# Two-layer graph convolution followed by a top-two mixture-of-experts feed-forward block

A Trainium2 kernel in raw Bass, and a series of changes to it. Each change is traced through the code, then its result is given.

The kernel gives each engine its own instruction stream in one block and orders the streams with counted semaphores. In each of two layers the Pool engine gathers source rows for 392 groups of 512 edges from `ytab[l]` into a ring of `MR` slots of `msg`, the vector engine builds the weighted selection `sel`, and the tensor engine's `group` multiplies the two into PSUM and raises `s_part`. The vector engine's `add` puts each product into a 96-column window of `accT` and raises `s_added`. After every four groups the scalar engine copies one 128-node block out of `accT` for the linear map: layer 0 writes the result to `ytab[1]`, and layer 1 goes on to the residual, the normalisation, the router and eight experts. For each expert, `hidden` fills a bank of `psH`, `gelu` writes one of the two halves of `hS`, `project` multiplies that half, and `share` accumulates the weighted result.

## The inputs

The reference program's inputs, by name, type and shape:

~~~text
x: float32 [12500, 256]
src: int32 [200000]
dst: int32 [200000]
edge_weight: float32 [200000]
L0_gnn_W1: float32 [256, 256]
L0_gnn_b1: float32 [256]
L0_gnn_W2: float32 [256, 256]
L0_gnn_b2: float32 [256]
L0_ffn_router_w: float32 [8, 256]
L0_ffn_w1: float32 [8, 256, 256]
L0_ffn_b1: float32 [8, 256]
L0_ffn_w2: float32 [8, 256, 256]
L0_ffn_b2: float32 [8, 256]
~~~

## The kernel

This version passes the check below. Parts that the changes do not touch are left out, as marked.

~~~python
from contextlib import ExitStack
import concourse.bass as bass
from concourse import mybir
F32 = mybir.dt.float32
I32 = mybir.dt.int32
U32 = mybir.dt.uint32
ALU = mybir.AluOpType
ACT = mybir.ActivationFunctionType
AX = mybir.AxisListType
P = 128
N, D, NEDGE, NEXP = 12500, 256, 200000, 8
KD = D // P
NB = -(-N // P)
NP = NB * P
LAST = N - (NB - 1) * P
GE = 512
GT = GE // P
R = 4
MR = 5
NI = 98
NG = NI * R
NT = NG * GT
LO, HI = 16, 6
W = LO * HI
GQ = 98
GC = NG // GQ
FULLC = NEDGE // (GQ * GE)
REST = NEDGE - FULLC * GQ * GE
RESTQ, RESTE = REST // GE, REST % GE
PAD = P
DUMMY = PAD + NP
ACCW = DUMMY + P
DTOP, DNONE = NB + 1, NB
EPS = 1e-5
TINY = 1.2e-38
CH = 24
DT = 2
XS = 7
assert NG * GE >= NEDGE and FULLC == GC - 1 and R * GT == 16 and NI == NB == 2 * XS * (NI // (2 * XS))
def build(nc, x, src, dst, ew, gw1, gb1, gw2, gb2, rw, ew1, eb1, ew2, eb2, out):
    ctx = ExitStack()
    def sb(name, shape, dt=F32):
        return ctx.enter_context(nc.sbuf_tensor(name, shape, dt))
    def pb(name):
        return ctx.enter_context(nc.psum_tensor(name, [P, 512], F32))
    def sem(name):
        return ctx.enter_context(nc.semaphore(name))
    ytab = [nc.dram_tensor(f"ytab{l}", [NP + l * P, D], F32).ap() for l in range(2)]
    gtab = nc.dram_tensor("gtab", [3, NG], F32).ap()
    dtab = nc.dram_tensor("dtab", [2, P], F32).ap()
# ... lines 51 to 53 left out
    def early(words):
        v = accbuf[:, at[0]:at[0] + words]
        at[0] += words
        return v
    GW = GC * GE
    dst_i = early(GW)[0:GQ, :].bitcast(I32).rearrange("q (c e) -> q c e", c=GC)
# ... lines 60 to 68 left out
    hiT = early(NT)
    rows = early(3 * NG)[0:1, :].rearrange("o (t g) -> o t g", t=3)
    ones_row = early(NG)[0:1, :]
    xcum = early(NG + 1)[0:1, :]
    cmax = early(NI)[0:1, :]
    cmax_i = early(NI)[0:1, :].bitcast(I32)
# ... lines 75 to 78 left out
    plain = early(1)[0:1, :]
    mv = early(NB * 2).rearrange("p (b t) -> p b t", t=2)
    degT = early(P)[0:NB, :]
    lnscale = early(NB)
    lnbias = early(NB)
    assert at[0] <= KD * ACCW
    TC = ACCW // LO
    assert R * TC <= 2 * GW
    degw = accbuf[0:LO, 0:R * TC].rearrange("l (r c) -> l r c", r=R)
    srcT = sb("srcT", [P, NT], I32)
    relT = sb("relT", [P, NT])
    ewT = sb("ewT", [P, NT])
    msg = sb("msg", [P, MR * GT, D])
    sel = sb("sel", [P, R * GT, W])
    xin, y1 = msg[:, 0:XS, :], msg[:, XS:2 * XS, :]
    selw = sel[:, :, :].rearrange("p c w -> p (c w)")
    onelo = selw[:, 0:2 * DT * P].rearrange("p (h k n) -> p h k n", h=2, k=DT)
    onehi = selw[:, 2 * DT * P:2 * DT * (P + NB)].rearrange("p (h k n) -> p h k n", h=2, k=DT)
    wlo = selw[:, 0:2 * R * GT * LO].rearrange("p (h k n) -> p h k n", h=2, k=R * GT)
    whi = selw[:, 2 * R * GT * LO:2 * R * GT * (LO + HI)].rearrange("p (h k n) -> p h k n", h=2, k=R * GT)
    xidx = sb("xidx", [P, GT], I32)
    xrel = sb("xrel", [P, GT])
    ident = sb("ident", [P, P])
    iota = sb("iota", [P, P])
    gmin = sb("gmin", [GQ, GC])
# ... lines 104 to 106 left out
    gextra = sb("gextra", [GQ, GC])
    tbase = sb("tbase", [1, NG], I32)
    textra = sb("textra", [1, NG + 1], I32)
    tgeneral = sb("tgeneral", [1, 1], I32)
    tslot = sb("tslot", [1, 5, NI], I32)
# ... lines 112 to 144 left out
    gap = sb("gap", [P, 1])
    th = sb("th", [P, 1])
    wts = sb("wts", [P, 2])
    pick = sb("pick", [P, NEXP])
    comb = [sb(f"comb{u}", [P, NEXP]) for u in range(2)]
    combT = sb("combT", [NEXP, P])
    hS = sb("hS", [P, 2, KD, P])
    part = [pb(f"part{i}") for i in range(2)]
    psG, psT = pb("psG"), pb("psT")
    psH = [pb(f"psH{i}") for i in range(2)]
    psY = [pb(f"psY{i}") for i in range(2)]
    y1banks = [*part, psG, *psH, *psY]
    wide = [*part, *psH, *psY]
    def sums_of(l, n):
        return wide[n % len(wide)] if l == 0 else part[n % 2]
    ps_lin, ps_b2 = psG[:, 0:D], psG[:, D:2 * D]
    ps_tok, ps_lg, ps_comb = psT[:, 0:D], psT[:, D:D + NEXP], psT[0:NEXP, 384:512]
    held = {e: sem(f"held_{n}") for e, n in ((nc.vector, "dve"), (nc.scalar, "act"), (nc.tensor, "pe"), (nc.sync, "sp"), (nc.gpsimd, "pool"))}
    def hold(eng):
        eng.sem_inc(held[eng], 1)
    s_pads = sem("s_pads")
    s_edges = sem("s_edges")
    s_const = sem("s_const")
    s_spare = sem("s_spare")
    s_wts = sem("s_wts")
    s_chain = sem("s_chain")
    s_gout = sem("s_gout")
# ... lines 172 to 188 left out
    s_rwt = sem("s_rwt")
    s_xin = [sem(f"s_xin{i}") for i in range(XS)]
    s_xused = sem("s_xused")
    s_mv = sem("s_mv")
    s_std = sem("s_std")
    s_var = sem("s_var")
    s_dinv = sem("s_dinv")
    s_dtab = sem("s_dtab")
    s_y1 = sem("s_y1")
    s_y1T = sem("s_y1T")
    s_y1C = sem("s_y1C")
    s_y1out = [sem(f"s_y1out{i}") for i in range(XS)]
    s_msg = [sem(f"s_msg{r}") for r in range(MR)]
    s_sel = sem("s_sel")
    s_part = sem("s_part")
    s_added = sem("s_added")
    s_xfree = [sem(f"s_xfree{l}") for l in range(2)]
    s_xidx = [sem(f"s_xidx{l}") for l in range(2)]
    s_xmsg = [sem(f"s_xmsg{l}") for l in range(2)]
    s_xsel = [sem(f"s_xsel{l}") for l in range(2)]
    s_xpart = [sem(f"s_xpart{l}") for l in range(2)]
    s_xdone = [sem(f"s_xdone{l}") for l in range(2)]
    s_agg = [sem(f"s_agg{l}") for l in range(2)]
    s_lin = [sem(f"s_lin{l}") for l in range(2)]
    s_linD = [sem(f"s_linD{l}") for l in range(2)]
    s_y2 = sem("s_y2")
    s_y2T = sem("s_y2T")
    s_y2C = sem("s_y2C")
    s_y2out = sem("s_y2out")
    s_xl = [sem(f"s_xl{u}") for u in range(2)]
# ... lines 219 to 226 left out
    s_gap = sem("s_gap")
    s_th = sem("s_th")
    s_comb = sem("s_comb")
    s_combT = sem("s_combT")
    s_combC = sem("s_combC")
    s_b2 = sem("s_b2")
    s_bias = sem("s_bias")
    s_h = sem("s_h")
    s_gelu = sem("s_gelu")
    s_y = sem("s_y")
    s_yadd = sem("s_yadd")
    s_out = sem("s_out")
    block = ctx.enter_context(nc.Block())
    def words(eng, ap, n, low, high, why="they were worked out of node numbers below N, within these bounds"):
        _, v = nc.values_load_multi_w_load_instructions(ap, engines=[eng.engine], min_val=low, max_val=high,
                                                        skip_runtime_bounds_check_because=why)
        return v[0:n]
    def general(eng):
        return words(eng, tgeneral[0:1, 0:1], 1, 0, 1)[0]
    def bases_at(eng, at_row):
        return words(eng, tbase[0:1, bass.ds(at_row * R, R)], R, PAD - (W - LO), DUMMY - LO)
    C1, E1, C2, E2, ROW = range(5)
    def slot_word(eng, t, k):
        low, high = {C1: (PAD, DUMMY), E1: (0, NB + 1), C2: (PAD, DUMMY), E2: (0, NB + 1), ROW: (0, N - P)}[t]
        return words(eng, tslot[0:1, t, k - 1:k], 1, low, high)[0]
    class Slot:
        def __init__(self, k, u, pair=None, col=None, entry=None, row=None):
            self.k, self.u, self.pair = k, u, (k + u) // 2 if pair is None else pair
            self.col, self.entry, self.row = col, entry, row
    def late(eng, l, body):
        def places(n):
            if isinstance(n, int) and n == 0 and l == 1:
                return dict(col=PAD + N - P, entry=DTOP, row=N - P)
            c = n * -P + (NB - 1) * P
            return dict(col=c + PAD, entry=n * -1 + (NB - 1), row=c)
        for n in range(2):
            body(Slot(NI + 1 + n, (NI + 1 + n) % 2, **places(n)))
        with eng.Fori(1, NB // 2) as j:
            for u in range(2):
                body(Slot(j * 2 + (NI + 1 + u), (NI + 1 + u) % 2, pair=j + (NI // 2 + 1), **places(j * 2 + u)))
    def wait(eng, s, count):
        if not isinstance(count, int):
            eng.wait_ge(s, count)
        elif count > 0:
            eng.wait_ge(s, count)
    def stand(eng, slot):
        if not isinstance(slot.k, int):
            hold(eng)
    NTR = 4 * GC
    @block.sync
    def _(sp):
# ... lines 278 to 290 left out
        def load_x(turn, j, k, n):
            sp.wait_ge(s_xused, (j + turn * (NB // XS)) * XS + k + 1)
            hold(sp)
            sp.dma_start(xin[0:n, k, :], x[bass.ds(j * (XS * P) + k * P, n), :]).then_inc(s_xin[k], 16)
        def store_y1(j, k):
            sp.wait_ge(s_y1, j * XS + k + 1)
            hold(sp)
            sp.dma_start(ytab[0][bass.ds(j * (XS * P) + k * P, P), :], y1[:, k, :]).then_inc(s_y1out[k], 16)
        with sp.Fori(0, NB // XS - 1) as j:
# ... lines 300 to 305 left out
        def turn(j, rows_of_last):
            for k in range(XS):
                store_y1(j - 1, k)
            for k in range(XS):
                sp.wait_ge(s_y1out[k], j * 16)
                hold(sp)
                load_x(1, j, k, P if k < XS - 1 else rows_of_last)
# ... lines 313 to 317 left out
        def further(l):
            with sp.Fori(0, NG) as g:
                sp.wait_ge(s_xfree[l], g + 1)
                hold(sp)
                sp.dma_start(xidx[:, :], srcT[:, bass.ds(g * GT, GT)]).then_inc(s_xidx[l], 16)
        def store_y2(s):
            sp.wait_ge(s_y2, s.k)
            wait(sp, s_y2out, s.k * 16 - 16)
            stand(sp, s)
            sp.dma_start(ytab[1][bass.ds(s.col - PAD, P), :], yS[s.u][:, :]).then_inc(s_y2out, 16)
        def load_x2(s):
            wait(sp, s_x2, s.k - 2)
            stand(sp, s)
            sp.dma_start(xS[s.u][:, :], x[bass.ds(s.row, P), :]).then_inc(s_xl[s.u], 16)
        def store_out(s):
            sp.wait_ge(s_yadd, s.k * NEXP)
            wait(sp, s_out, s.k * 16 - 16)
            stand(sp, s)
            sp.dma_start(out[bass.ds(s.row, P), :], res[s.u][:, :]).then_inc(s_out, 16)
        def both(s):
            load_x2(s)
            store_out(s)
# ... lines 340 to 342 left out
        with sp.If(general(sp) > 0):
            further(0)
            late(sp, 0, store_y2)
            sp.wait_ge(s_y2out, (NI + NB) * 16)
            sp.wait_ge(s_y2C, NI + NB)
        sp.wait_ge(s_y2out, NI * 16)
        sp.wait_ge(s_y2C, NI)
        slots = {}
        for k in range(1, NI + 3):
# ... lines 352 to 362 left out
    def _(pool):
        pool.memset(ident[:, :], 0.0).then_inc(s_const, 1)
        pool.iota(iota[:, :], [[1, P]], base=0, channel_multiplier=0, allow_small_or_imprecise_dtypes=True).then_inc(s_const, 1)
        pool.wait_ge(s_const, 2)
        pool.affine_select(out=ident[:, :], in_=ident[:, :], compare_op=ALU.not_equal, fill=1.0, base=0,
                           pattern=[[-1, P]], channel_multiplier=1).then_inc(s_const, 1)
        pool.wait_ge(s_digits, 1)
        with pool.If(general(pool) > 0):
            with pool.Fori(0, NT // (2 * DT)) as j:
                for h in range(2):
                    pool.wait_ge(s_hieq, j * 2 + h + 1)
                    hold(pool)
                    pool.tensor_tensor(onehi[:, h, :, :], onehi[:, h, :, :],
                                       ewT[:, bass.ds((j * 2 + h) * DT, DT)].unsqueeze(2).broadcast_to([P, DT, NB]), ALU.mult)\
                        .then_inc(s_onehi, 1)
        with pool.Else():
            with pool.Fori(0, NI // 2) as j:
                for h in range(2):
                    pool.wait_ge(s_wheq, j * 2 + h + 1)
                    hold(pool)
                    pool.tensor_tensor(whi[:, h, :, :], whi[:, h, :, :],
                                       ewT[:, bass.ds((j * 2 + h) * R * GT, R * GT)].unsqueeze(2).broadcast_to([P, R * GT, HI]),
                                       ALU.mult).then_inc(s_whi, 1)
        for l in range(2):
            if l == 0:
                for k in range(XS):
                    pool.wait_ge(s_y1out[k], NB // XS * 16)
                pool.wait_ge(s_y1C, NB + XS)
            else:
                pool.wait_ge(s_y2out, NI * 16)
            for n in range(NG):
                q, g = l * NG + n, NG - 1 - n
                r = q % MR
                wait(pool, s_part, q - MR + 1)
                for j in range(GT):
                    pool.indirect_dma_start(msg[:, r * GT + j, :], None, ytab[l], bass.IndirectOffsetOnAxis(
                        ap=srcT[:, g * GT + j:g * GT + j + 1].bitcast(U32), axis=0)).then_inc(s_msg[r], 16)
            with pool.If(general(pool) > 0):
                pool.wait_ge(s_part, (l + 1) * NG)
                with pool.Fori(0, NG) as g:
                    pool.wait_ge(s_xidx[l], g * 16 + 16)
                    hold(pool)
                    for j in range(GT):
                        pool.indirect_dma_start(msg[:, j, :], None, ytab[l], bass.IndirectOffsetOnAxis(
                            ap=xidx[:, j:j + 1].bitcast(U32), axis=0)).then_inc(s_xmsg[l], 16)
                if l == 0:
                    pool.wait_ge(s_y2out, (NI + NB) * 16)
    @block.scalar
    def _(act):
        for l, (w, b) in enumerate(((gw1, gb1), (gw2, gb2))):
# ... lines 413 to 419 left out
        for n in range(NTR):
# ... lines 421 to 423 left out
            act.activation(tile[:, c * GQ * GT:(c + 1) * GQ * GT].rearrange("p (q j) -> p j q", j=GT),
                           (psH[n % 2])[:, 0:GT * GQ].rearrange("p (j q) -> p j q", j=GT), ACT.Copy).then_inc(s_edgeC, 1)
        act.wait_ge(s_rwt, 1)
        act.activation(rwT[:, :, :].rearrange("p k e -> p (k e)"), psG[:, 0:KD * NEXP], ACT.Copy).then_inc(s_rwt, 1)
# ... lines 428 to 434 left out
            act.dma_start(dtab.rearrange("b p -> p b"), dinv[:, NB - 2:NB]).then_inc(s_dtab, 16)
        act.wait_ge(s_dtab, 16)
        top_rows = dtab.rearrange("b p -> (b p)")[LAST:LAST + P].rearrange("(p o) -> p o", o=1)
        act.dma_start(dinv[:, DTOP:DTOP + 1], top_rows).then_inc(s_dtab, 16)
        with act.Fori(0, NB // XS) as j:
            for k in range(XS):
                act.wait_ge(s_y1T, j * XS + k + 1)
                hold(act)
                act.activation(accT[:, :, bass.ds(j * (XS * P) + k * P + PAD, P)],
                               y1banks[k][:, 0:D].rearrange("p (k n) -> p k n", k=KD), ACT.Copy).then_inc(s_y1C, 1)
        def sums(l, s):
            wait(act, s_lin[l], s.k - 1)
            if l == 0:
                wait(act, s_y2C, s.k - 1)
            stand(act, s)
            act.activation(aggS[:, :, :], accT[:, :, bass.ds(s.col, P)], ACT.Copy).then_inc(s_agg[l], 1)
        def back(s):
            act.wait_ge(s_y2T, s.k)
            stand(act, s)
            act.activation(accT[:, :, bass.ds(s.col, P)], ps_tok.rearrange("p (k n) -> p k n", k=KD), ACT.Copy).then_inc(s_y2C, 1)
        def token(s):
            act.wait_ge(s_tokT, s.k)
            wait(act, s_h, (s.k - 2) * NEXP)
            wait(act, s_lg, s.k - 2)
            stand(act, s)
            act.activation(tokS[s.u][:, :, :], ps_tok.rearrange("p (k n) -> p k n", k=KD), ACT.Copy).then_inc(s_tokC, 1)
        def tanh(s):
            act.wait_ge(s_gap, s.k)
            wait(act, s_comb, s.k - 1)
            stand(act, s)
            act.activation(th[:, :], gap[:, :], ACT.Tanh, scale=0.5).then_inc(s_th, 1)
        def weightsT(s):
            act.wait_ge(s_combT, s.k)
            wait(act, s_b2, s.k - 1)
            stand(act, s)
            act.activation(combT[:, :], ps_comb, ACT.Copy).then_inc(s_combC, 1)
        def gelu(s, e):
            act.wait_ge(s_h, (s.k - 1) * NEXP + e + 1)
            wait(act, s_y, (s.k - 1) * NEXP + e - 1)
            stand(act, s)
            for m in range(KD):
                g = act.activation(hS[:, e % 2, m, :], psH[e % 2][:, m * P:(m + 1) * P], ACT.Gelu, bias=b1_s[:, e, m:m + 1])
            g.then_inc(s_gelu, 1)
        def late0(s):
            sums(0, s)
            back(s)
        def late1(s):
            sums(1, s)
            token(s)
            tanh(s)
            weightsT(s)
            for e in range(NEXP):
                gelu(s, e)
        act.wait_ge(s_tables, 1)
        for k in range(1, NI + 1):
            s = Slot(k, k % 2, col=slot_word(act, C1, k))
            act.wait_ge(s_added, k * R)
            sums(0, s)
            back(s)
        with act.If(general(act) > 0):
            act.wait_ge(s_xdone[0], 1)
            late(act, 0, late0)
        last = None
        for k in range(1, NI + 2):
            s = Slot(k, k % 2, col=slot_word(act, C2, k)) if k <= NI else None
            if last:
                gelu(last, 0)
                gelu(last, 1)
            if s:
                act.wait_ge(s_added, NG + k * R)
                sums(1, s)
            if last:
                weightsT(last)
                for e in range(2, NEXP - 1):
                    gelu(last, e)
# ... lines 510 to 520 left out
    def _(pe):
# ... lines 522 to 524 left out
        for n in range(NTR):
# ... lines 526 to 529 left out
            for j in range(GT):
                t = pe.transpose(psH[n % 2][:, j * GQ:(j + 1) * GQ], tile[:, c, j * P:(j + 1) * P], ident[0:GQ, 0:GQ])
            t.then_inc(s_edgeT, 1)
        pe.wait_ge(s_wts, 9 * 16)
# ... lines 534 to 536 left out
        def deg_step(j, h, first, last):
            pe.wait_ge(s_onelo, j * 2 + h + 1)
            pe.wait_ge(s_onehi, j * 2 + h + 1)
            for k in range(DT):
                m = pe.matmul(psT[0:NB, 0:P], onehi[:, h, k, :], onelo[:, h, k, :], start=first and k == 0,
                              stop=last and k == DT - 1, skip_group_check=True)
            m.then_inc(s_degmm, 1)
        pe.wait_ge(s_digits, 1)
# ... lines 545 to 552 left out
        with pe.Else():
            with pe.Fori(0, NI // 2) as j:
                for h in range(2):
                    pe.wait_ge(s_wlo, j * 2 + h + 1)
                    pe.wait_ge(s_whi, j * 2 + h + 1)
                    hold(pe)
                    for r in range(R):
                        for k in range(GT):
                            m = pe.matmul(part[h][0:LO, r * HI:(r + 1) * HI], wlo[:, h, r * GT + k, :], whi[:, h, r * GT + k, :],
                                          start=(k == 0), stop=(k == GT - 1))
                    m.then_inc(s_wmm, 1)
# ... lines 564 to 569 left out
        with pe.Fori(0, NB // XS) as j:
            for k in range(XS):
                pe.wait_ge(s_y1, j * XS + k + 1)
                pe.wait_ge(s_y1C, j * XS + k + 1)
                hold(pe)
                for m in range(KD):
                    t = pe.transpose(y1banks[k][:, m * P:(m + 1) * P], y1[:, k, m * P:(m + 1) * P], ident[:, :])
                t.then_inc(s_y1T, 1)
        pe.wait_ge(s_y1C, NB + XS)
        def sums(l, s, biases_behind=1):
            pe.wait_ge(s_agg[l], s.k)
            wait(pe, s_linD[l], s.k - 1)
            if l == 1:
                wait(pe, s_bias, s.k - biases_behind)
            stand(pe, s)
            for k in range(KD):
                m = pe.matmul(ps_lin, aggS[:, k, :], gw[l][:, k, :], start=(k == 0), stop=(k == KD - 1))
            m.then_inc(s_lin[l], 1)
        def turn_y2(s):
            pe.wait_ge(s_y2, s.k)
            wait(pe, s_y2C, s.k - 1)
            stand(pe, s)
            for k in range(KD):
                t = pe.transpose(psT[:, k * P:(k + 1) * P], yS[s.u][:, k * P:(k + 1) * P], ident[:, :])
            t.then_inc(s_y2T, 1)
        def turn_tok(s):
            pe.wait_ge(s_tok, s.k)
            wait(pe, s_tokC, s.k - 1)
            wait(pe, s_combC, s.k - 1)
            stand(pe, s)
            for k in range(KD):
                t = pe.transpose(psT[:, k * P:(k + 1) * P], tok[:, k * P:(k + 1) * P], ident[:, :])
            t.then_inc(s_tokT, 1)
        def logits(s):
            pe.wait_ge(s_tokC, s.k)
            wait(pe, s_lgD, s.k - 1)
            stand(pe, s)
            for k in range(KD):
                m = pe.matmul(ps_lg, tokS[s.u][:, k, :], rwT[:, k, :], start=(k == 0), stop=(k == KD - 1))
            m.then_inc(s_lg, 1)
        def turn_comb(s):
            pe.wait_ge(s_comb, s.k)
            wait(pe, s_combC, s.k - 1)
            pe.wait_ge(s_lgD, s.k)
            stand(pe, s)
            pe.transpose(ps_comb, comb[s.u][:, :], ident[:, :]).then_inc(s_combT, 1)
        def bias2(s, lin_read):
            pe.wait_ge(s_combC, s.k)
            pe.wait_ge(s_linD[1], lin_read)
            wait(pe, s_bias, s.k - 1)
            stand(pe, s)
            pe.matmul(ps_b2, combT[:, :], b2_s[:, :], start=True, stop=True).then_inc(s_b2, 1)
        def hidden(s, e):
            if e == 0:
                pe.wait_ge(s_tokC, s.k)
            wait(pe, s_gelu, (s.k - 1) * NEXP + e - 1)
            stand(pe, s)
            for m in range(KD):
                for k in range(KD):
                    mm = pe.matmul(psH[e % 2][:, m * P:(m + 1) * P], w1_s[:, e, k, m * P:(m + 1) * P], tokS[s.u][:, k, :],
                                   start=(k == 0), stop=(k == KD - 1))
            mm.then_inc(s_h, 1)
        def project(s, e):
            pe.wait_ge(s_gelu, (s.k - 1) * NEXP + e + 1)
            wait(pe, s_yadd, (s.k - 1) * NEXP + e - 1)
            stand(pe, s)
            for m in range(KD):
                mm = pe.matmul(psY[e % 2][:, 0:D], hS[:, e % 2, m, :], w2_s[:, e, m, :], start=(m == 0), stop=(m == KD - 1))
            mm.then_inc(s_y, 1)
        def products(slot, tile0, sel0):
            for h in range(KD):
                for j in range(GT):
                    m = pe.matmul(slot[:, h * W:(h + 1) * W], msg[:, tile0 + j, h * P:(h + 1) * P], sel[:, sel0 + j, :],
                                  start=(j == 0), stop=(j == GT - 1))
            return m
        def group(l, n):
            q, r = l * NG + n, n % R
            m = q % MR
            if l == 0 and n % 2 == 0:
                pe.wait_ge(s_msg[(q + 1) % MR], ((q + 1) // MR + 1) * (16 * GT))
            pe.wait_ge(s_msg[m], (q // MR + 1) * (16 * GT))
            pe.wait_ge(s_sel, q + 1)
            if l == 1:
                pe.wait_ge(s_added, q - 1)
            products(sums_of(l, n), m * GT, r * GT).then_inc(s_part, 1)
        def further(l):
            with pe.Fori(0, NG) as g:
                x0, x1 = words(pe, textra[0:1, bass.ds(g, 2)], 2, 0, NG * (NP // W + 1), why=None)
                pe.wait_ge(s_xmsg[l], g * (16 * GT) + 16 * GT)
                hold(pe)
                with pe.If(x1 > x0):
                    with pe.Fori(x0, x1) as n:
                        pe.wait_ge(s_xsel[l], n + 1)
                        hold(pe)
                        products(part[0], 0, 0).then_inc(s_xpart[l], 1)
                hold(pe)
        def late0(s):
            sums(0, s)
            turn_y2(s)
        def late1(s):
            sums(1, s)
            turn_tok(s)
            logits(s)
            turn_comb(s)
            bias2(s, s.k)
            for e in range(NEXP):
                hidden(s, e)
                if e:
                    project(s, e - 1)
            project(s, NEXP - 1)
        for i in range(NI):
            s = Slot(i, i % 2) if i else None
            group(0, R * i)
            group(0, R * i + 1)
            if s:
                sums(0, s)
            group(0, R * i + 2)
            group(0, R * i + 3)
            if s:
                turn_y2(s)
        sums(0, Slot(NI, NI % 2))
        turn_y2(Slot(NI, NI % 2))
        with pe.If(general(pe) > 0):
            further(0)
            late(pe, 0, late0)
            pe.wait_ge(s_y2C, NI + NB)
        pe.wait_ge(s_y2C, NI)
        last = None
        for i in range(NI + 2):
            s = Slot(i, i % 2) if 0 < i <= NI else None
            g = i < NI
            if last:
                hidden(last, 0)
                hidden(last, 1)
            if g:
                group(1, R * i)
            if last:
                turn_comb(last)
# ... lines 708 to 716 left out
            if g:
                group(1, R * i + 1)
            if last:
                bias2(last, s.k if s else last.k)
                project(last, 3)
                hidden(last, 5)
# ... lines 723 to 726 left out
            if g:
                group(1, R * i + 2)
            if last:
                project(last, 5)
# ... lines 731 to 735 left out
            if g:
                group(1, R * i + 3)
            if last:
                project(last, 7)
# ... lines 740 to 744 left out
    def _(v):
        n_chain = [0]
        def link(ins):
            n_chain[0] += 1
            ins.then_inc(s_chain, 1)
            v.wait_ge(s_chain, n_chain[0])
# ... lines 751 to 817 left out
        def digits(numbers, low):
            link(v.tensor_copy(dst_i32, numbers))
            link(v.tensor_scalar(digit_i, dst_i32, 2 ** low - 1, None, ALU.bitwise_and))
            link(v.tensor_copy(loT, digit_i))
            link(v.tensor_scalar(digit_i, dst_i32, low, None, ALU.arith_shift_right))
            link(v.tensor_copy(hiT, digit_i))
            v.sem_inc(s_digits, 1)
        def one_hot(out, n, digit, t, tiles):
            return v.tensor_tensor(out, iota[:, 0:n].unsqueeze(1).broadcast_to([P, tiles, n]),
                                   digit[:, bass.ds(t, tiles)].unsqueeze(2).broadcast_to([P, tiles, n]), ALU.is_equal)
        def statistics(q, k):
            v.wait_ge(s_xin[k], q * 16 + 16)
            hold(v)
            v.bn_stats(stats[:, k, :], xin[:, k, :]).then_inc(s_xused, 1)
        def end_turn(q):
            for k in range(XS):
                v.wait_ge(s_xused, q * XS + (k + 1 + XS))
                hold(v)
                v.bn_aggr(mv7[:, k, :], stats[:, k, :]).then_inc(s_mv, 1)
            v.wait_ge(s_mv, q * (XS + 1) + XS)
            hold(v)
            v.tensor_copy(mv[:, bass.ds(q * XS, XS), :], mv7[:, :, :]).then_inc(s_mv, 1)
# ... lines 840 to 852 left out
        with v.Else():
            n_chain[0] = links_before
            digits(relT[:, :], LO.bit_length() - 1)
            def window_digits(i, h):
                one_hot(whi[:, h, :, :], HI, hiT, i * (R * GT), R * GT).then_inc(s_wheq, 1)
                one_hot(wlo[:, h, :, :], LO, loT, i * (R * GT), R * GT).then_inc(s_wlo, 1)
            def window_adds(i, h):
                bases = bases_at(v, i)
                v.wait_ge(s_wmm, i + 1)
                v.wait_ge(s_wadd, i + 1)
                hold(v)
                for r in range(R):
                    to = degw[:, r, bass.ds(bases[r] // LO, HI)]
                    t = v.tensor_tensor(to, to, part[h][0:LO, r * HI:(r + 1) * HI], ALU.add)
                t.then_inc(s_wadd, 1)
            v.memset(degw[:, :, :], 0.0).then_inc(s_wadd, 1)
# ... lines 869 to 902 left out
        with v.Fori(0, NB // XS) as j:
            for k in range(XS):
                b = j * XS + k
                v.wait_ge(s_xin[k], j * 16 + (NB // XS + 1) * 16)
                v.wait_ge(s_y1C, b + 1)
                hold(v)
                v.tensor_scalar(y1[:, k, :], xin[:, k, :], lnsc_f[:, bass.ds(b, 1)], lnbi_f[:, bass.ds(b, 1)],
                                ALU.mult, ALU.add).then_inc(s_y1, 1)
                v.wait_ge(s_y1, b + 1)
                hold(v)
                v.sem_inc(s_xused, 1)
        def selection(q):
            g, r = NG - 1 - q % NG, q % R
            wait(v, s_part, q - R + 1)
            for j in range(GT):
                t = v.tensor_scalar(sel[:, r * GT + j, :], iota[:, 0:W], relT[:, g * GT + j:g * GT + j + 1],
                                    ewT[:, g * GT + j:g * GT + j + 1], ALU.is_equal, ALU.mult)
            t.then_inc(s_sel, 1)
        def add(q, base):
            v.wait_ge(s_part, q + 1)
            wait(v, s_added, q)
            to = accT[:, :, bass.ds(base, W)]
            v.tensor_tensor(to, to, sums_of(q // NG, q % NG)[:, 0:KD * W].rearrange("p (k w) -> p k w", k=KD), ALU.add).then_inc(s_added, 1)
        def further(l):
            with v.Fori(0, NG) as g:
                x0, x1 = words(v, textra[0:1, bass.ds(g, 2)], 2, 0, NG * (NP // W + 1), why=None)
                base = words(v, tbase[0:1, bass.ds(g, 1)], 1, PAD - (W - LO), DUMMY - LO)[0]
                v.tensor_copy(xrel[:, :], relT[:, bass.ds(g * GT, GT)])
                v.drain()
                with v.If(x1 > x0):
                    with v.Fori(x0, x1) as n:
                        v.tensor_scalar(xrel[:, :], xrel[:, :], float(W), None, ALU.add)
                        v.drain()
                        for j in range(GT):
                            v.tensor_scalar(sel[:, j, :], iota[:, 0:W], xrel[:, j:j + 1], ewT[:, bass.ds(g * GT + j, 1)],
                                            ALU.is_equal, ALU.mult)
                        v.drain()
                        v.sem_inc(s_xsel[l], 1)
                        v.wait_ge(s_xpart[l], n + 1)
                        hold(v)
                        at_col = v.snap(base - (n - x0 + 1) * W).with_bounds(min_val=0, max_val=DUMMY - W)
                        to = accT[:, :, bass.ds(at_col, W)]
                        v.tensor_tensor(to, to, part[0][:, 0:KD * W].rearrange("p (k w) -> p k w", k=KD), ALU.add)
                        v.drain()
                hold(v)
                v.wait_ge(s_xmsg[l], g * (16 * GT) + 16 * GT)
                hold(v)
                v.sem_inc(s_xfree[l], 1)
            v.drain()
            v.sem_inc(s_xdone[l], 1)
        class Chain:
            def __init__(self, s):
                self.s, self.at, self.n = s, (s.k - 1) * CH, 0
            def __call__(self, ins):
                self.n += 1
                ins.then_inc(s_ln, 1)
                v.wait_ge(s_ln, self.at + self.n)
                stand(v, self.s)
            def end(self):
                assert self.n < CH
                v.sem_inc(s_ln, CH - self.n)
        def linear(l, s):
            v.wait_ge(s_lin[l], s.k)
            stand(v, s)
            v.scalar_tensor_tensor(lin[:, :], ps_lin, dinv[:, bass.ds(s.entry, 1)], gb[l][:, :], ALU.mult, ALU.add).then_inc(s_linD[l], 1)
        def table2(s):
            v.wait_ge(s_linD[0], s.k)
            wait(v, s_y2out, (s.k - 2) * 16)
            wait(v, s_y2T, s.k - 2)
            stand(v, s)
            v.tensor_scalar(yS[s.u][:, :], lin[:, :], 0.0, dinv[:, bass.ds(s.entry, 1)], ALU.max, ALU.mult).then_inc(s_y2, 1)
        def residual(s):
            v.wait_ge(s_linD[1], s.k)
            v.wait_ge(s_xl[s.u], s.pair * 16)
            stand(v, s)
            v.scalar_tensor_tensor(x2[:, :], lin[:, :], 0.0, xS[s.u][:, :], ALU.max, ALU.add).then_inc(s_x2, 1)
        def moments(s, then):
            v.wait_ge(s_x2, s.k)
            stand(v, s)
            then(v.bn_stats(st1[:, :], x2[:, :]))
            then(v.bn_aggr(mv1[:, :], st1[:, :]))
            then(v.tensor_scalar(var1[:, :], mv1[:, 1:2], EPS, None, ALU.add))
            then(v.tensor_scalar(halfi[:, :], var1[:, :].bitcast(I32), 1, None, ALU.arith_shift_right))
            then(v.tensor_scalar(rs[:, :].bitcast(I32), halfi[:, :], -1.0, float(0x5f3759df), ALU.mult, ALU.add))
        def newton(s, then):
            then(v.tensor_scalar(nt1[:, :], rs[:, :], rs[:, :], var1[:, :], ALU.mult, ALU.mult))
            then(v.tensor_scalar(nt2[:, :], nt1[:, :], -0.5, 1.5, ALU.mult, ALU.add))
            then(v.tensor_tensor(rs[:, :], rs[:, :], nt2[:, :], ALU.mult))
        def token(s):
            wait(v, s_tokT, s.k - 1)
            stand(v, s)
            v.tensor_scalar(tok[:, :], x2[:, :], mv1[:, 0:1], rs[:, :], ALU.subtract, ALU.mult).then_inc(s_tok, 1)
        def start_sum(s):
            v.wait_ge(s_tok, s.k)
            stand(v, s)
            v.tensor_tensor(front[s.u][:, :], x2[:, :], tok[:, :], ALU.add).then_inc(s_front, 1)
        def router(s, then):
            v.wait_ge(s_lg, s.k)
            stand(v, s)
            v.tensor_copy(lg[:, :], ps_lg).then_inc(s_lgD, 1)
            v.wait_ge(s_lgD, s.k)
            stand(v, s)
            then(v.max(top[:, :], lg[:, :]))
            v.tensor_tensor(gap[:, :], top[:, 0:1], top[:, 1:2], ALU.subtract).then_inc(s_gap, 1)
            then(v.max_index(topi[:, :], top[:, :], lg[:, :]))
            then(v.tensor_copy(topf[:, :], topi[:, 0:2]))
        def weights(s, then):
            v.wait_ge(s_th, s.k)
            wait(v, s_combT, s.k - 2)
            stand(v, s)
            v.tensor_scalar(wts[:, 0:1], th[:, :], 0.5, 0.5, ALU.mult, ALU.add)
            then(v.tensor_scalar(wts[:, 1:2], th[:, :], -0.5, 0.5, ALU.mult, ALU.add))
            v.tensor_scalar(pick[:, :], iota[:, 0:NEXP], topf[:, 0:1], wts[:, 0:1], ALU.is_equal, ALU.mult)
            then(v.tensor_scalar(comb[s.u][:, :], iota[:, 0:NEXP], topf[:, 1:2], wts[:, 1:2], ALU.is_equal, ALU.mult))
            v.tensor_tensor(comb[s.u][:, :], comb[s.u][:, :], pick[:, :], ALU.add).then_inc(s_comb, 1)
        def share(s, e):
            v.wait_ge(s_y, (s.k - 1) * NEXP + e + 1)
            wait(v, s_yadd, (s.k - 1) * NEXP + e)
            if e == 0:
                v.wait_ge(s_comb, s.k)
# ... lines 1023 to 1025 left out
            if e == NEXP - 1:
                wait(v, s_out, (s.k - 2) * 16)
            stand(v, s)
            v.scalar_tensor_tensor((mix if e < NEXP - 1 else res[s.u])[:, :], psY[e % 2][:, 0:D], comb[s.u][:, e:e + 1],
                                   (mix if e else front[s.u])[:, :], ALU.mult, ALU.add).then_inc(s_yadd, 1)
        def biases(s):
            v.wait_ge(s_b2, s.k)
            v.wait_ge(s_yadd, (s.k - 1) * NEXP + 5)
            stand(v, s)
            v.tensor_tensor(mix[:, :], ps_b2, mix[:, :], ALU.add).then_inc(s_bias, 1)
        def late0(s):
            linear(0, s)
            table2(s)
# ... lines 1039 to 1074 left out
        with v.If(general(v) > 0):
            further(0)
            late(v, 0, late0)
            v.wait_ge(s_y2C, NI + NB)
        for r in range(R):
            selection(NG + r)
        v.wait_ge(s_y2C, NI)
        v.wait_ge(s_dtab, 32)
        last = None
# ... lines 1084 to 1087 left out
            def turn(r):
                if bases:
                    q = NG + i * R + r
                    add(q, bases[R - 1 - r])
                    if q + R < 2 * NG:
                        selection(q + R)
# ... lines 1094 to 1137 left out
_INS = ["x", "src", "dst", "edge_weight", "L0_gnn_W1", "L0_gnn_b1", "L0_gnn_W2", "L0_gnn_b2",
        "L0_ffn_router_w", "L0_ffn_w1", "L0_ffn_b1", "L0_ffn_w2", "L0_ffn_b2"]
def kernel(**inputs):
# ... lines 1141 to 1145 left out
    for name in _INS:
        a = np.ascontiguousarray(inputs[name])
        arrays[f"in_{name}"] = a
        args.append(nc.dram_tensor(f"in_{name}", a.shape, mybir.dt.from_np(a.dtype), kind="ExternalInput").ap())
    out = nc.dram_tensor("out", [N, D], F32, kind="ExternalOutput").ap()
# ... lines 1151 to 1154 left out
~~~

## The check

Each version is built for the chip and then run in the instruction-level simulator with its race detector on. The run must end, and the outputs must be finite and agree with the reference within bounds. A version can fail by a data race (a PSUM bank conflict among them), a semaphore race, a deadlock, NaN or inf, wrong values, a read of memory that it has not written, or a refusal by the build. The simulator fills memory that was never written with NaN and refuses most reads of bytes that still belong to an earlier tile.

## Change 1, to the kernel above

~~~diff
--- before.py
+++ after.py
@@ -236,6 +236,7 @@
     s_y = sem("s_y")
     s_yadd = sem("s_yadd")
     s_out = sem("s_out")
+    s_rest = sem("s_rest")
     block = ctx.enter_context(nc.Block())
     def words(eng, ap, n, low, high, why="they were worked out of node numbers below N, within these bounds"):
         _, v = nc.values_load_multi_w_load_instructions(ap, engines=[eng.engine], min_val=low, max_val=high,
@@ -397,6 +398,10 @@
                 for j in range(GT):
                     pool.indirect_dma_start(msg[:, r * GT + j, :], None, ytab[l], bass.IndirectOffsetOnAxis(
                         ap=srcT[:, g * GT + j:g * GT + j + 1].bitcast(U32), axis=0)).then_inc(s_msg[r], 16)
+                if l == 0 and n % 2 == 1:
+                    for u in range(2):
+                        wait(pool, s_rest, n // 2 * 2 + u)
+                        pool.memset(hS[:, u, :, :], 0.0).then_inc(s_rest, 1)
             with pool.If(general(pool) > 0):
                 pool.wait_ge(s_part, (l + 1) * NG)
                 with pool.Fori(0, NG) as g:
~~~

The change adds `s_rest` and has the Pool engine zero both halves of `hS` after every second group of layer 0, each memset waiting on `s_rest` and raising it. Two things are to be checked: whether each memset is ordered after the previous write of the same half of `hS`, and whether the first `gelu` write to each half is ordered after its last memset.

`NG` is 392, so odd `n` gives 196 passes of two memsets. The waits ask for `n // 2 * 2 + u`: 0, 1, 2, 3 and on to 391, which is each time the number of memsets issued before. `wait` emits nothing for 0. Every memset therefore starts after the previous one has completed, and so after the previous zeroing of its own half. The chain among the memsets holds.

The last pair comes at `n` = 391. Half 0 waits for 390, half 1 waits for 391 and raises `s_rest` to 392. Pool passes the wait for 391 before its layer 1 gathers, and `group(1, 0)` waits for those, so half 0 is settled before `hidden` raises `s_h`.

No wait asks for 392. `gelu` with `e` = 1 in slot 1 waits only for `s_h` at 2, its `s_y` count being 0, and writes `hS[:, 1, m, :]`. The Trainium skill's GPSIMD page says that completion gates only what waits on the instruction's semaphore, so a landed gather does not vouch for the memset before it. The zeroing of half 1 and the `gelu` write have no order.

Verdict: it fails with a data race.

Result: the version failed with a data race.

~~~text
RaceCondition: Single-core race (core 0)
WRITE(hS) without proper synchronization with prior op WRITE(hS) which is Pool instruction #2066, but this WRITE is only synchronized with Pool instructions through #2065.
Prior Instruction I-8951 :  PL Memset wait:S[s_rest]>=391 out=[dt.float32@hS_set+256:[[512, 128], [1, 256]]] mode=Const constant=0  update:S[s_rest]++1
Current Instruction I-15615 : ACT Activation wait:S[s_h]>=2 out=[dt.float32@hS_set+256:[[512, 128], [1, 128]]] in=[dt.float32@psH1_set:[[512, 128], [1, 128]], dt.float32@b1_s_set+2:[[16, 128], [1, 1]], 1, 0] func=ActivationFunctionType.Gelu 
Prior Instruction Traceback:
  File 
~~~

## Change 2, to the kernel above

~~~diff
--- before.py
+++ after.py
@@ -397,6 +397,9 @@
                 for j in range(GT):
                     pool.indirect_dma_start(msg[:, r * GT + j, :], None, ytab[l], bass.IndirectOffsetOnAxis(
                         ap=srcT[:, g * GT + j:g * GT + j + 1].bitcast(U32), axis=0)).then_inc(s_msg[r], 16)
+                if l == 0 and n % 2 == 1:
+                    for u in range(2):
+                        pool.memset(hS[:, u, :, :], 0.0)
             with pool.If(general(pool) > 0):
                 pool.wait_ge(s_part, (l + 1) * NG)
                 with pool.Fori(0, NG) as g:
~~~

The change has the Pool engine zero both halves of `hS` after every second group of layer 0, with no semaphore wait or increment on the memsets. Two things are to be checked: whether successive memsets of the same half of `hS` are ordered against each other, and whether the last memset of each half completes before `gelu` first writes that half.

`if l == 0 and n % 2 == 1` is first true at `n` = 1 and next at `n` = 3, and each time `pool.memset(hS[:, u, :, :], 0.0)` writes half 0 and then half 1. Between the two writes of half 0 Pool issues the memset of half 1 and 2 * `GT` = 8 gathers. The waits `wait(pool, s_part, q - MR + 1)` carry counts -2 and -1 there, for which `wait` emits nothing. The gathers raise `s_msg`, which Pool does not await, and the memsets raise nothing. The Trainium skill's GPSIMD page states that consecutive Pool instructions are no barrier between the cores. The second write of half 0 has no order after the first, which is a race on `hS` at `n` = 3.

On a chip this pair does no harm: each core serves the same 16 partitions both times, in its own order, and both writes store 0.0.

The second place holds another fault. `gelu` waits on `s_h` and `s_y`, and nothing signals that the memsets at `n` = 391 are complete. The `gelu` writes belong to layer 1, so the pair at `n` = 3 is met first.

Verdict: it fails with a data race.

Result: the version failed with a data race.

~~~text
RaceCondition: Single-core race (core 0)
WRITE(hS) without proper synchronization with prior op WRITE(hS) which is Pool instruction #115, but this WRITE is only synchronized with Pool instructions through #106.
Prior Instruction I-3102 :  PL Memset out=[dt.float32@hS_set:[[512, 128], [1, 256]]] mode=Const constant=0 
Current Instruction I-3128 :  PL Memset out=[dt.float32@hS_set:[[512, 128], [1, 256]]] mode=Const constant=0 
~~~

## Change 3, to the kernel above

~~~diff
--- before.py
+++ after.py
@@ -236,6 +236,7 @@
     s_y = sem("s_y")
     s_yadd = sem("s_yadd")
     s_out = sem("s_out")
+    s_rest = sem("s_rest")
     block = ctx.enter_context(nc.Block())
     def words(eng, ap, n, low, high, why="they were worked out of node numbers below N, within these bounds"):
         _, v = nc.values_load_multi_w_load_instructions(ap, engines=[eng.engine], min_val=low, max_val=high,
@@ -397,6 +398,10 @@
                 for j in range(GT):
                     pool.indirect_dma_start(msg[:, r * GT + j, :], None, ytab[l], bass.IndirectOffsetOnAxis(
                         ap=srcT[:, g * GT + j:g * GT + j + 1].bitcast(U32), axis=0)).then_inc(s_msg[r], 16)
+                if l == 0 and n % 2 == 1:
+                    for u in range(2):
+                        wait(pool, s_rest, n // 2 * 2 + u)
+                        pool.memset(hS[:, u, :, :], 0.0).then_inc(s_rest, 1)
             with pool.If(general(pool) > 0):
                 pool.wait_ge(s_part, (l + 1) * NG)
                 with pool.Fori(0, NG) as g:
@@ -494,6 +499,7 @@
         with act.If(general(act) > 0):
             act.wait_ge(s_xdone[0], 1)
             late(act, 0, late0)
+        act.wait_ge(s_rest, NG // 2 * 2)
         last = None
         for k in range(1, NI + 2):
             s = Slot(k, k % 2, col=slot_word(act, C2, k)) if k <= NI else None
~~~

The change has the Pool engine zero the halves of `hS` during layer 0, chained through a new `s_rest`, and makes the scalar engine await `s_rest` before its layer 1 loop. Two things are to be checked: whether all `NG // 2 * 2` increments can occur without scalar work behind that wait, and whether every memset of `hS` is ordered against the other writes of that half.

Odd `n` below `NG` = 392 gives 196 passes of two memsets, each with `.then_inc(s_rest, 1)`, so the total is 392, exactly `NG // 2 * 2`. Before the new wait the scalar engine has issued its whole layer 0 loop, whose last pass, `k` = 98, held `act.wait_ge(s_added, k * R)` at 392. By then every layer 0 product has been added, so all layer 0 gathers have landed. Any memsets still due on Pool wait only on `s_rest` itself, and they stand ahead of Pool's `general` branch and of layer 1. No increment needs scalar work behind the wait.

The memsets wait for `n // 2 * 2 + u`, that is 0, 1, 2 up to 391, the number issued before each. Each one therefore follows the completion of its predecessor and of the earlier zeroing of its half.

`gelu` writes `hS[:, e % 2, m, :]` from the layer 1 loop, after the scalar engine has seen 392, so both final memsets are complete. `gelu` then fills both `m` blocks of a half before `project` reads it behind `s_gelu`, so no zero from a memset reaches a product.

Verdict: it passes the check.

Result: the version passed the check.
